# A change to a kernel

A Trainium2 kernel in raw Bass. Each change is traced through the code before it is run; then its result is given, and at the end why.

## The inputs

From the reference program:

~~~python
kernel_name = 'mk_adj_ffn_d4_adj_r2_86b6fa'
~~~

The reference program's inputs, by name, type and shape:

~~~text
x: float32 [1354, 256]
adj: float32 [1354, 1354]
L0_gnn_W: float32 [256, 256]
L0_gnn_b: float32 [256]
L0_ffn_Wg: float32 [256, 8]
L0_ffn_W1: float32 [8, 256, 512]
L0_ffn_b1: float32 [8, 512]
L0_ffn_W2: float32 [8, 512, 256]
L0_ffn_b2: float32 [8, 256]
L1_ffn_gate_w: float32 [8, 256]
L1_ffn_gate_b: float32 [8]
L1_ffn_sw1: float32 [2, 1024, 256]
L1_ffn_sb1: float32 [2, 1024]
L1_ffn_sw2: float32 [2, 256, 1024]
L1_ffn_sb2: float32 [2, 256]
L1_ffn_rw1: float32 [8, 1024, 256]
L1_ffn_rb1: float32 [8, 1024]
L1_ffn_rw2: float32 [8, 256, 1024]
L1_ffn_rb2: float32 [8, 256]
L2_gnn_W_node: float32 [256, 256]
L2_gnn_b_node: float32 [256]
L2_gnn_K: float32 [4, 256, 256]
L2_gnn_A_self: float32 [4, 256]
L2_gnn_A_neigh: float32 [4, 256]
L2_ffn_in_proj_w: float32 [1024, 256]
L2_ffn_conv_w: float32 [512, 1, 4]
L2_ffn_conv_b: float32 [512]
L2_ffn_x_proj_w: float32 [48, 512]
L2_ffn_dt_proj_w: float32 [512, 16]
L2_ffn_dt_proj_b: float32 [512]
L2_ffn_A_log: float32 [512, 16]
L2_ffn_D_skip: float32 [512]
L2_ffn_out_proj_w: float32 [256, 512]
L2_ffn_moe_w1: float32 [2, 512, 256]
L2_ffn_moe_b1: float32 [2, 512]
L2_ffn_moe_w2: float32 [2, 256, 512]
L2_ffn_moe_b2: float32 [2, 256]
L3_gnn_W_sa: float32 [256, 256]
L3_gnn_a_sa: float32 [1, 512]
L3_gnn_W_gcnb: float32 [256, 256]
L3_gnn_b_gcnb: float32 [256]
L3_gnn_Wa: float32 [1, 512]
L3_gnn_ba: float32 [1]
L3_gnn_Wb: float32 [1, 512]
L3_gnn_bb: float32 [1]
L3_ffn_Wr: float32 [256, 8]
L3_ffn_W1: float32 [8, 256, 1024]
L3_ffn_b1: float32 [8, 1024]
L3_ffn_W2: float32 [8, 1024, 256]
L3_ffn_b2: float32 [8, 256]
~~~

## The kernel

This version passes the check below. Parts that the changes do not touch are left out, as marked.

~~~python
from contextlib import ExitStack
import concourse.bass as bass
from concourse import mybir
F32 = mybir.dt.float32
F16 = mybir.dt.float16
ALU = mybir.AluOpType
ACT = mybir.ActivationFunctionType
AX_X = mybir.AxisListType.X
P = 128
N = 1354
D = 256
KD = D // P
NT = -(-N // P)
LAST = N - (NT - 1) * P
CW = 512
NC = -(-N // CW)
TPC = CW // P
XC = D + 4
DI = 512
DB = DI // P
DS = 16
DR = 16
TAPS = 4
VB = 2
MW = 452
MN = NC * MW
EPS = 1e-5
NEG = -10000000000.0
H_BANKS, Y_BANKS = 4, 2
CHUNK_W = [min(CW, N - c * CW) for c in range(NC)]
CHUNK_T = [range(c * TPC, min((c + 1) * TPC, NT)) for c in range(NC)]
def rows(t):
    return P if t < NT - 1 else LAST
FFN = {"f0": (8, 4), "f1": (10, 8), "f2": (2, 4), "f3": (8, 8)}
T_ITEMS = KD * NC
STAGES = [
# ... lines 37 to 57 left out
Y_END = _y
LOADS0 = {"f0": 0, "f1": 8, "f2": 18, "f3": 20}
XS, WS, HS = 256.0, 256.0, 64.0
PIECE = 1024
PIECES = {k: 2 * fb * KD * P // PIECE for k, (_, fb) in FFN.items()}
PIECE0, ITEM0 = {}, {}
# ... lines 64 to 68 left out
LN = {n: i for i, n in enumerate(["g0", "f0", "g1", "f1", "g2", "m_a", "m_b", "f2", "g3", "f3"])}
GROUPS = [range(0, 2 * TPC), range(2 * TPC, NT)]
GROUP_C = [range(0, 2), range(2, NC)]
J_GROUPS = [(0, 6), (6, NT)]
def ln_count(ln, g):
    if ln in ("m_a", "m_b"):
        return 2 * LN["m_a"] + 2 * g + (1 if ln == "m_a" else 2)
    return 2 * LN[ln] + g + 1
GATE = {"f0": 0, "f1": 1, "f3": 2}
DMA = 16
def build(nc, a, out):
    ctx = ExitStack()
    with ctx:
        def sb(name, shape):
            return ctx.enter_context(nc.sbuf_tensor(name, shape, F32))
        def sb16(name, shape):
            return ctx.enter_context(nc.sbuf_tensor(name, shape, F16))
        def sem(name):
            return ctx.enter_context(nc.semaphore(name))
        x = sb("x", [P, NT, D])
        xn = sb("xn", [P, NT, XC])
        xT = sb("xT", [P, KD * NT * P])
# ... lines 91 to 95 left out
        work = sb("work", [P, 2 * NT * CW])
        V = sb("V", [P, NT * XC])
# ... lines 98 to 101 left out
        before = sb("before", [P, 64])
# ... lines 103 to 135 left out
        adj3 = adjT[:, :].rearrange("p (j n) -> p j n", j=NT)
        V3 = V[:, :].rearrange("p (j n) -> p j n", j=NT)
        block3 = [work[:, h * NT * CW:(h + 1) * NT * CW].rearrange("p (j n) -> p j n", j=NT) for h in range(2)]
        hT = {fb: [[work[:, h * fb * CW:(h + 1) * fb * CW].bitcast(F16)[:, q * fb * CW:(q + 1) * fb * CW]
                    .rearrange("p (f n) -> p f n", f=fb) for q in range(2)] for h in range(2)] for fb in (4, 8)}
        x16 = [work[:, 8192:8192 + KD * NT * P].bitcast(F16)[:, q * KD * NT * P:(q + 1) * KD * NT * P]
               .rearrange("p (k n) -> p k n", k=KD) for q in range(2)]
        hraw = xn[:, :, :].rearrange("p t n -> p (t n)")[:, 0:4 * CW].rearrange("p (r n) -> p r n", r=4)
        cnt = work[:, 4096:4096 + N]
        mxp = work[:, 4096 + N:4096 + 2 * N]
        cmp = [V[:, N + 704 * i:N + 704 * (i + 1)] for i in range(2)]
        nB = V[:, 0:N]
        g0w = gw[:, 0:KD * D].rearrange("p (k n) -> p k n", k=KD)
        g2n = gw[:, 0:KD * D].rearrange("p (k n) -> p k n", k=KD)
        spare = block3[1].rearrange("p j n -> p (j n)")
        g2k = spare[:, 3072:3072 + 4 * KD * D].rearrange("p (h k n) -> p h k n", h=4, k=KD)
        g3r = spare[:, 0:KD * XC].rearrange("p (k n) -> p k n", k=KD)
        g3l = spare[:, 520:520 + KD * XC].rearrange("p (k n) -> p k n", k=KD)
        g3t = spare[:, 1040:1040 + KD * D].rearrange("p (k n) -> p k n", k=KD)
        g3a = spare[:, 1552:1552 + 4].rearrange("p (k n) -> p k n", k=KD)
        uT3 = spare[:, 0:3072].rearrange("p (k n) -> p k n", k=KD)
        xs = adjT[:, 0:DB * MN].rearrange("p (d n) -> p d n", d=DB)
        o = DB * MN
        delta, u, zg = [adjT[:, o + i * DB * MW:o + (i + 1) * DB * MW].rearrange("p (d n) -> p d n", d=DB)
                        for i in range(3)]
# ... lines 161 to 178 left out
        XB = xT[:, 0:NT * D].rearrange("p (j n) -> p j n", j=NT)
        psH = [ctx.enter_context(nc.psum_tensor(f"psH{i}", [P, 512], F32)) for i in range(H_BANKS)]
        psY = [ctx.enter_context(nc.psum_tensor(f"psY{i}", [P, 512], F32)) for i in range(Y_BANKS)]
        psM = [ctx.enter_context(nc.psum_tensor(f"psM{i}", [P, 512], F32)) for i in range(2)]
# ... lines 183 to 199 left out
        h_hi = sem("h_hi")
        h_split = sem("h_split")
# ... lines 202 to 205 left out
        chain = sem("chain")
        ln_var = sem("ln_var")
        ln_std = sem("ln_std")
        ln_out = sem("ln_out")
# ... lines 210 to 221 left out
        blk_exp = sem("blk_exp")
        blk = sem("blk")
# ... lines 224 to 255 left out
            def load_expert(stage_, e, slot, q):
                k, n = stage_[1], PIECES[stage_]
                fb = FFN[stage_][1]
                sp.dma_start(b1[:, slot, 0:fb], a[f"b1_{k}"][bass.ds(e, 1)].rearrange("a p f -> (a p) f")).then_inc(b_in[slot], DMA)
                sp.dma_start(b2[:, slot, :], a[f"b2_{k}"][bass.ds(e, 1)].broadcast_to([P, D])).then_inc(b_in[slot], DMA)
                for i in range(n):
                    w = a[f"w{1 + i // (n // 2)}_{k}"][bass.ds(e, 1)].rearrange("a p f -> (a p) f")
                    o_ = i % (n // 2) * PIECE
                    sp.wait_ge(w_split, q + (i + 1))
                    sp.dma_start(stage[:, i % 2, :], w[:, o_:o_ + PIECE]).then_inc(st_in[i % 2], DMA)
            def load_first(stage_, before_stage):
                for s in range(2):
                    if before_stage:
                        n = FFN[before_stage][0]
                        sp.wait_ge(y_used, Y_BANKS + Y0[before_stage] + NT * (n - 1 + s))
                    load_expert(stage_, s, s, PIECE0[stage_] + s * PIECES[stage_])
            def load_rest(stage_):
                n = FFN[stage_][0]
                with sp.Fori(1, n // 2) as pair:
                    for s in range(2):
                        sp.wait_ge(y_used, pair * 2 * NT + (Y_BANKS + Y0[stage_] + NT * (s - 1)))
                        load_expert(stage_, pair * 2 + s, s, pair * (2 * PIECES[stage_]) + (PIECE0[stage_] + s * PIECES[stage_]))
# ... lines 278 to 289 left out
        def _(pool):
# ... lines 291 to 300 left out
            pool.wait_ge(part_done, 1)
            pool.wait_ge(y_used, Y_BANKS + Y0["f0"])
            pool.partition_all_reduce(nB, cnt, P, bass.bass_isa.ReduceOp.add).then_inc(all_done, 1)
            pool.partition_all_reduce(row[:, 0:N], mxp, P, bass.bass_isa.ReduceOp.max).then_inc(all_done, 1)
            pool.dma_start(g2n, a["g2n"]).then_inc(gw_in, DMA)
            pool.wait_ge(y_used, Y_BANKS + Y0["g2"])
            pool.dma_start(g2k, a["g2k"]).then_inc(gk_in, DMA)
            pool.wait_ge(blk_exp, 2 * NC)
            for dst, key in ((mwin, "mwin"), (mwx, "mwx"), (mwdt, "mwdt"), (mwo, "mwo")):
                pool.dma_start(dst, a[key]).then_inc(mw_in, DMA)
            pool.sem_inc(m_hcp, 2)
            mul = nc.gpsimd.tensor_tensor
            def every(ap):
                return ap.rearrange("p (o n) -> p o n", o=1).broadcast_to([P, DB - VB, MW])
# ... lines 315 to 317 left out
                def times_b(n):
                    pool.wait_ge(m_bcs, c * DS + (n + 3))
                    if n >= 2:
                        pool.wait_ge(m_h, c * DS + (n - 1))
                    mul(dBx[n % 2][:, VB:DB, :], u[:, VB:DB, :], every(Bs[n % 4]), ALU.mult).then_inc(m_db, 1)
# ... lines 323 to 334 left out
            for dst, key in ((g3t, "g3t"), (g3a, "g3a"), (g3l[:, :, 0:D + 2], "g3l"), (g3r[:, :, 0:D], "g3sa"),
                             (g3r[:, :, D + 2:D + 4], "g3x")):
                pool.dma_start(dst, a[key]).then_inc(gw_in, DMA)
            pool.wait_ge(adj_again, DMA)
        @block.tensor
        def _(pe):
            pe.sem_inc(y_done, 1)
            pe.wait_ge(ident_in, DMA)
            def transposes(src, stage, ln):
                i = H0[stage]
                for g, chunks in enumerate(GROUP_C):
                    pe.wait_ge(ln_out, ln_count(ln, g))
                    for c in chunks:
                        for k in range(KD):
                            pe.wait_ge(h_used, i + 1)
                            for n, t in enumerate(CHUNK_T[c]):
                                last = nc.tensor.transpose(psH[i % H_BANKS][:, n * P:(n + 1) * P],
                                                           src[:, t, k * P:(k + 1) * P], ident[:, :])
                            last.then_inc(h_done, 1)
                            i += 1
                pe.wait_ge(h_used, H_BANKS + i)
            def gate_logits(stage):
                g = GATE[stage]
                for t in range(NT):
                    for k in range(KD):
                        last = nc.tensor.matmul(psM[0][:, t * 8:(t + 1) * 8], xT3[:, k, t * P:(t + 1) * P],
                                                wgate[:, g, k, :], start=(k == 0), stop=(k == KD - 1))
                last.then_inc(g_done, 1)
            def ffn(stage):
                experts, fb = FFN[stage]
                h0, y0, i0 = H0[stage], Y0[stage], ITEM0[stage]
                per_h, per_y, per_w = 2 * NC * fb, 2 * NT, 2 * PIECES[stage]
                parts = ((0, 0), (0, 1), (1, 0))
                pe.wait_ge(x_split, X_SPLIT0[stage] + 1)
                def body(pair):
                    def hidden(s, c):
                        for f in range(fb):
                            i = (s * NC + c) * fb + f
                            pe.wait_ge(h_used, pair * per_h + (h0 + i + 1))
                            for k in range(KD):
                                for wq, xq in parts:
                                    last = nc.tensor.matmul(psH[(h0 + i) % H_BANKS][:, 0:CHUNK_W[c]],
                                                            wparts[:, s, 0, wq, (k * fb + f) * P:(k * fb + f + 1) * P],
                                                            x16[xq][:, k, c * CW:c * CW + CHUNK_W[c]],
                                                            start=(k == wq == xq == 0), stop=(k == KD - 1 and wq == 1))
                            last.then_inc(h_done, 1)
                    def output(s, c):
                        pe.wait_ge(h_split, pair * (per_h // 2) + (2 + (i0 + (s * NC + c + 1) * fb) // 2))
                        for n, t in enumerate(CHUNK_T[c]):
                            i = s * NT + t
                            pe.wait_ge(y_used, pair * per_y + (y0 + i + 1))
                            for f in range(fb):
                                for hq, wq in parts:
                                    last = nc.tensor.matmul(psY[(y0 + i) % Y_BANKS][0:rows(t), 0:D],
                                                            hT[fb][(s * NC + c) % 2][hq][:, f, n * P:n * P + rows(t)],
                                                            wparts[:, s, 1, wq, f * D:(f + 1) * D],
                                                            start=(f == hq == wq == 0), stop=(f == fb - 1 and hq == 1))
                            last.then_inc(y_done, 1)
                    order = [(s, c) for s in range(2) for c in range(NC)]
                    for n, (s, c) in enumerate(order):
                        if c == 0:
                            pe.wait_ge(w_split, pair * per_w + (2 + PIECE0[stage] + s * PIECES[stage] + PIECES[stage] // 2))
                        hidden(s, c)
                        if c == 0:
                            pe.wait_ge(w_split, pair * per_w + (2 + PIECE0[stage] + (s + 1) * PIECES[stage]))
                        if n:
                            output(*order[n - 1])
                    output(*order[-1])
                if experts > 2:
                    with pe.Fori(0, experts // 2 - 1) as pair:
                        body(pair)
                body(experts // 2 - 1)
            def attend(y, tiles, src, off, values, cols, built=None, before=0):
                for t in tiles:
                    pe.wait_ge(y_used, y + 1)
                    for j in range(NT):
                        if built is not None and t == tiles[0] and j in (J_GROUPS[0][0], J_GROUPS[1][0]):
                            pe.wait_ge(built, before + 1 + (j > 0))
                        last = nc.tensor.matmul(psY[y % Y_BANKS][0:rows(t), 0:cols],
                                                src[0:rows(j), j, t * P - off:t * P - off + rows(t)],
                                                values[0:rows(j), j, 0:cols], start=(j == 0), stop=(j == NT - 1))
                    last.then_inc(y_done, 1)
                    y += 1
                return y
            def project(y, src3, w3, blocks, cols):
                for t in range(NT):
                    pe.wait_ge(y_used, y + 1)
                    for k in range(blocks):
                        last = nc.tensor.matmul(psY[y % Y_BANKS][0:rows(t), 0:cols], src3[:, k, t * P:t * P + rows(t)],
                                                w3[:, k, 0:cols], start=(k == 0), stop=(k == blocks - 1))
                    last.then_inc(y_done, 1)
                    y += 1
                return y
            transposes(xn, "g0", "g0")
            pe.wait_ge(ones_set, 1)
            for j in range(NT):
                pe.wait_ge(adj_in[j], DMA)
                for t in range(NT):
                    last = nc.tensor.matmul(psM[1][0:rows(t), t:t + 1], adj3[0:rows(j), j, t * P:t * P + rows(t)], ones[0:rows(j), 0:1],
                                            start=(j == t == 0), stop=(j == t == NT - 1), skip_group_check=True)
            last.then_inc(deg_done, 1)
            pe.wait_ge(g0_in, DMA)
            y = project(Y0["g0"], xT3, g0w, KD, D)
            pe.wait_ge(v_ready, 1)
            attend(y, range(NT), adj3, 0, V3, D)
            transposes(xn, "t_f0", "f0")
            pe.wait_ge(const_in, DMA * N_CONST)
            gate_logits("f0")
            ffn("f0")
            pe.wait_ge(ln_out, 2 * LN["g1"] + 2)
            y = Y0["g1"]
            for c in range(NC):
                y = attend(y, CHUNK_T[c], block3[c % 2], c * CW, xn, D + 1, blk, 2 * c)
            transposes(V3, "t_f1", "f1")
            gate_logits("f1")
            ffn("f1")
            transposes(xn, "g2", "g2")
            pe.wait_ge(gw_in, DMA)
            i = H0["g2"] + T_ITEMS
            for k2 in range(KD):
                for c in range(NC):
                    pe.wait_ge(h_used, i + 1)
                    for k in range(KD):
                        last = nc.tensor.matmul(psH[i % H_BANKS][:, 0:CHUNK_W[c]], g2n[:, k, k2 * P:(k2 + 1) * P],
                                                xT3[:, k, c * CW:c * CW + CHUNK_W[c]], start=(k == 0), stop=(k == KD - 1))
                    last.then_inc(h_done, 1)
                    i += 1
            pe.wait_ge(h_used, H_BANKS + i)
            pe.wait_ge(kmean, 1)
            y = project(Y0["g2"], uT3, g2k[:, 0], KD, D)
            pe.wait_ge(v_ready, 2)
            for c in range(NC):
                y = attend(y, CHUNK_T[c], block3[c % 2], c * CW, V3, D + 1, blk_exp, 2 * c)
            transposes(xh, "mamba_in", "m_b")
            pe.wait_ge(mw_in, 4 * DMA)
            i = H0["mamba_in"] + T_ITEMS
            for d in range(DB):
                for c in range(NC):
                    pe.wait_ge(h_used, i + 1)
                    for k in range(KD):
                        last = nc.tensor.matmul(psH[i % H_BANKS][:, 0:MW], mwin[:, k, d * P:(d + 1) * P],
                                                xT3[:, k, c * MW:(c + 1) * MW], start=(k == 0), stop=(k == KD - 1))
                    last.then_inc(h_done, 1)
                    i += 1
            pe.wait_ge(xs_ready, DB)
# ... lines 480 to 505 left out
                def spread(n):
                    pe.wait_ge(m_bcs, c * DS + (n + 1))
                    nc.tensor.matmul(psB[n % 2][:, 0:MW], ident[0:48, DR + n:DR + n + 1].broadcast_to([48, P]),
                                     dbcc[:, :], start=True, stop=True)
                    nc.tensor.matmul(psC[n % 2][:, 0:MW], ident[0:48, DR + DS + n:DR + DS + n + 1].broadcast_to([48, P]),
                                     dbcc[:, :], start=True, stop=True).then_inc(m_bc, 1)
# ... lines 512 to 534 left out
            pe.wait_ge(a_used, 1)
            i = H0["g3"] + T_ITEMS
            for c in range(NC):
                pe.wait_ge(h_used, i + 1)
                for k in range(KD):
                    last = nc.tensor.matmul(psH[i % H_BANKS][:, 0:CHUNK_W[c]], g3r[:, k, D:D + 1].broadcast_to([P, P]),
                                            xT3[:, k, c * CW:c * CW + CHUNK_W[c]], start=(k == 0), stop=(k == KD - 1))
                last.then_inc(h_done, 1)
                i += 1
            y = project(y, xT3, g3r, KD, XC)
            pe.wait_ge(v_ready, 3)
            pe.wait_ge(adj_again, DMA)
            y = attend(y, range(NT), adj3, 0, V3, D + 2)
            for c in range(NC):
                y = attend(y, CHUNK_T[c], block3[c % 2], c * CW, xn, D + 1, blk, 2 * (NC + c))
            transposes(V3, "t_f3", "f3")
            gate_logits("f3")
            ffn("f3")
        @block.scalar
        def _(act):
            act.sem_inc(h_used, H_BANKS)
            act.sem_inc(m_bcs, 2)
            n_own = [0]
            def own(ins):
                n_own[0] += 1
                ins.then_inc(act_chain, 1)
                act.wait_ge(act_chain, n_own[0])
            def ln_root(ln, groups=(0, 1)):
                for g in groups:
                    i = slice(GROUPS[g][0], GROUPS[g][-1] + 1)
                    act.wait_ge(ln_var, ln_count(ln, g))
                    nc.scalar.activation(std[:, i], var[:, i], ACT.Sqrt).then_inc(ln_std, 1)
            def take(i, dst, width, func=ACT.Copy, rows_=P, **kw):
                act.wait_ge(h_done, i + 1)
                nc.scalar.activation(dst, psH[i % H_BANKS][0:rows_, 0:width], func, **kw).then_inc(h_used, 1)
            def take_transposes(stage, split=False):
                i = H0[stage]
                for c in range(NC):
                    for k in range(KD):
                        w = len(CHUNK_T[c]) * P
                        if split:
                            act.wait_ge(h_done, i + 1)
                            last = nc.scalar.activation(x16[0][:, k, c * CW:c * CW + w], psH[i % H_BANKS][:, 0:w], ACT.Copy, scale=XS)
                            last.then_inc(x_hi, 1)
                        take(i, xT3[:, k, c * CW:c * CW + w], w)
                        i += 1
            def weights_hi(stage_, pair, e, i):
                n = PIECES[stage_]
                q = PIECE0[stage_] + e * n + i
                act.wait_ge(st_in[i % 2], pair * (n * DMA) + (q // 2 + 1) * DMA)
                dst = wparts[:, e % 2, i // (n // 2), 0, i % (n // 2) * PIECE:(i % (n // 2) + 1) * PIECE]
                nc.scalar.activation(dst, stage[:, i % 2, :], ACT.Copy, scale=WS).then_inc(w_hi, 1)
            def first_weights_hi(stage_, half):
                for i in range(2 * half, min(2 * half + 2, PIECES[stage_])):
                    weights_hi(stage_, 0, 0, i)
            def gate_exp(stage, scale):
                act.wait_ge(g_shift, GATE[stage] + 1)
                nc.scalar.activation(pr[:, :, :], lg[:, :, :], ACT.Exp, scale=scale).then_inc(g_exp, 1)
            def ffn(stage_, func, middle=None):
                experts, fb = FFN[stage_]
                h0, i0 = H0[stage_], ITEM0[stage_]
                def body(pair, last_pair):
                    for s in range(2):
                        act.wait_ge(b_in[s], pair * (2 * DMA) + 2 * DMA * (LOADS0[stage_] // 2 + 1))
                        for c in range(NC):
                            for f in range(fb):
                                i = (s * NC + c) * fb + f
                                if f % 2 == 0:
                                    act.wait_ge(h_split, pair * (NC * fb) + ((i0 + i) // 2 + 1))
                                act.wait_ge(h_done, pair * (2 * NC * fb) + (h0 + i + 1))
                                nc.scalar.activation(hraw[:, (i0 + i) % 4, 0:CHUNK_W[c]], psH[(h0 + i) % H_BANKS][:, 0:CHUNK_W[c]],
                                                     func, bias=b1[:, s, f:f + 1], scale=1.0 / (XS * WS)).then_inc(h_used, 1)
                                if f == 1:
                                    s2, c2 = divmod(s * NC + c - 2, NC)
                                    act.wait_ge(y_done, pair * (2 * NT) + (Y0[stage_] + s2 * NT + CHUNK_T[c2][-1] + 2))
                                if f % 2 == 1:
                                    act.wait_ge(h_used, pair * (2 * NC * fb) + (H_BANKS + h0 + i + 1))
                                    j = (i0 + i) % 4 - 1
                                    nc.scalar.activation(hT[fb][(s * NC + c) % 2][0][:, f - 1:f + 1, 0:CHUNK_W[c]],
                                                         hraw[:, j:j + 2, 0:CHUNK_W[c]], ACT.Copy, scale=HS).then_inc(h_hi, 1)
                            if c == 1 and not (s == 1 and last_pair):
                                for i in range(PIECES[stage_]):
                                    weights_hi(stage_, pair, s + 1, i)
                if experts > 2:
                    with act.Fori(0, experts // 2 - 1) as pair:
                        body(pair, False)
                if middle:
                    middle()
                body(experts // 2 - 1, True)
# ... lines 624 to 631 left out
            gate_exp("f0", 1.0)
            def head_norms():
                act.wait_ge(all_done, 1)
                nc.scalar.activation(nB, nB, ACT.Sqrt).then_inc(cnt_root, 1)
            ffn("f0", ACT.Gelu_apprx_tanh, head_norms)
            ln_root("g1")
# ... lines 638 to 650 left out
            for c in range(NC):
                for g, (j0, j1) in enumerate(J_GROUPS):
                    act.wait_ge(blk_raw, 2 * c + g + 1)
                    b = block3[c % 2][:, j0:j1, 0:CHUNK_W[c]]
                    nc.scalar.activation(b, b, ACT.Exp).then_inc(blk_exp, 1)
            for g in (0, 1):
                ln_root("m_a", (g,))
# ... lines 658 to 662 left out
            def silu_of(d):
                act.wait_ge(conv_done, d + 1)
                nc.scalar.activation(xs[:, d, :], cacc[d % 2], ACT.Silu, bias=mcb[:, d:d + 1]).then_inc(xs_ready, 1)
# ... lines 666 to 679 left out
            PER = 4
# ... lines 681 to 696 left out
                def take_bc(n):
                    act.wait_ge(m_bc, c * DS + (n + 1))
                    if n >= 4:
                        act.wait_ge(m_hc, c * DS + (n - 1))
                        act.wait_ge(m_hcp, c * DS + (n - 1))
                    nc.scalar.activation(Bs[n % 4], psB[n % 2][:, 0:MW], ACT.Copy)
                    nc.scalar.activation(Cs[n % 4], psC[n % 2][:, 0:MW], ACT.Copy).then_inc(m_bcs, 1)
# ... lines 704 to 734 left out
            act.wait_ge(fin_ready, 1)
            nc.scalar.activation(XB[:, 0:2 * TPC, :], XB[:, 0:2 * TPC, :], ACT.Sigmoid).then_inc(fin_sig, 1)
            ln_root("f3", (0,))
            act.wait_ge(fin_ready, 2)
# ... lines 739 to 746 left out
        def _(dve):
# ... lines 748 to 753 left out
            tt, ts, stt = nc.vector.tensor_tensor, nc.vector.tensor_scalar, nc.vector.scalar_tensor_tensor
            def own(ins):
                n_own[0] += 1
                ins.then_inc(chain, 1)
                dve.wait_ge(chain, n_own[0])
            def ln_stats(src, g):
                i = slice(GROUPS[g][0], GROUPS[g][-1] + 1)
                for t in GROUPS[g]:
                    last = nc.vector.bn_stats(st[:, t, :], src[:, t, 0:D])
                own(last)
                for t in GROUPS[g]:
                    last = nc.vector.bn_aggr(mv[:, t, :], st[:, t, :])
                own(last)
                ts(var[:, i], mv[:, i, 1], EPS, None, ALU.add).then_inc(ln_var, 1)
            n_ln = [0]
            def ln_apply(src, dst, g):
                i = slice(GROUPS[g][0], GROUPS[g][-1] + 1)
                n_ln[0] += 1
                dve.wait_ge(ln_std, n_ln[0])
                own(nc.vector.reciprocal(rstd[:, i], std[:, i]))
                for t in GROUPS[g]:
                    last = ts(dst[:, t, 0:D], src[:, t, 0:D], mv[:, t, 0:1], rstd[:, t:t + 1], ALU.subtract, ALU.mult)
                last.then_inc(ln_out, 1)
                dve.wait_ge(ln_out, n_ln[0])
            def layernorm(src, dst):
                for g in (0, 1):
                    ln_stats(src, g)
                    ln_apply(src, dst, g)
            def finish_and_normalise(consume, settled, src, dst):
                for t in GROUPS[0]:
                    consume(t)
                settled(GROUPS[0][-1])
                ln_stats(src, 0)
                consume(GROUPS[1][0])
                ln_apply(src, dst, 0)
                for t in GROUPS[1][1:]:
                    consume(t)
                settled(NT - 1)
                ln_stats(src, 1)
                ln_apply(src, dst, 1)
            def weights_lo(stage_, pair, e, i):
                n = PIECES[stage_]
                dve.wait_ge(w_hi, pair * (2 * n) + (PIECE0[stage_] + e * n + i + 1))
                hi, lo = (wparts[:, e % 2, i // (n // 2), q, i % (n // 2) * PIECE:(i % (n // 2) + 1) * PIECE] for q in range(2))
                stt(lo, stage[:, i % 2, :], WS, hi, ALU.mult, ALU.subtract).then_inc(w_split, 1)
            def first_weights_lo(stage_, half):
                for i in range(2 * half, min(2 * half + 2, PIECES[stage_])):
                    weights_lo(stage_, 0, 0, i)
            def split_x(stage_):
                dve.wait_ge(x_hi, T_ITEMS * (X_SPLIT0[stage_] + 1))
                dve.wait_ge(h_used, H_BANKS + H0["t_" + stage_] + T_ITEMS)
                stt(x16[1], xT3, XS, x16[0], ALU.mult, ALU.subtract).then_inc(x_split, 1)
            def all_taken(stage):
                dve.wait_ge(y_used, Y_BANKS + Y0[stage])
            def wide(ap, n, w):
                return ap.unsqueeze(1).broadcast_to([P, n, w])
            def gating(stage, biased, renorm):
# ... lines 811 to 813 left out
                def per_token(v):
                    return v[:, :].unsqueeze(2).broadcast_to([P, NT, 8])
# ... lines 816 to 819 left out
                own(nc.vector.tensor_reduce(gmx[:, :], lg[:, :, :], AX_X, ALU.max))
                tt(lg[:, :, :], lg[:, :, :], per_token(gmx), ALU.subtract).then_inc(g_shift, 1)
                dve.wait_ge(g_exp, g + 1)
                own(nc.vector.tensor_reduce(gsum[:, :], pr[:, :, :], AX_X, ALU.add))
# ... lines 824 to 827 left out
                pe_ = pr[:, :, :].unsqueeze(3).broadcast_to([P, NT, 8, 8])
                tt(c0, pf, pe_, ALU.is_gt)
                own(tt(c1, pf, pe_, ALU.is_equal))
                c1f = cmp[1].rearrange("p (t e) -> p t e", e=64)
                own(tt(c1f, c1f, wide(before[:, :], NT, 64), ALU.mult))
                own(tt(cmp[0], cmp[0], cmp[1], ALU.add))
                own(nc.vector.tensor_reduce(rank[:, :, :], c0, AX_X, ALU.add))
                own(stt(gates[:, :, 0:8], rank[:, :, :], 2.0, pr[:, :, :], ALU.is_lt, ALU.mult))
                if renorm:
                    own(nc.vector.tensor_reduce(gsum[:, :], gates[:, :, 0:8], AX_X, ALU.add))
                    own(nc.vector.reciprocal(gsum[:, :], gsum[:, :]))
                    own(tt(gates[:, :, 0:8], gates[:, :, 0:8], per_token(gsum), ALU.mult))
            def ffn(stage_, tail, middle=None):
                experts, fb = FFN[stage_]
                y0, h0, i0 = Y0[stage_], H0[stage_], ITEM0[stage_]
                own(ts(gates_s[:, :, :], gates[:, :, :], 1.0 / (HS * WS), None, ALU.mult))
                def body(pair, last_pair):
                    def gate(g, s, t):
                        return g[0:rows(t), t, bass.ds(pair * 2 + s, 1)]
                    def split(s, c):
                        w = CHUNK_W[c]
                        for f in range(0, fb, 2):
                            i = (s * NC + c) * fb + f
                            raw = hraw[:, (i0 + i) % 4:(i0 + i) % 4 + 2, 0:w]
                            hi, lo = (hT[fb][(s * NC + c) % 2][q][:, f:f + 2, 0:w] for q in range(2))
                            dve.wait_ge(h_hi, pair * (NC * fb) + ((i0 + i) // 2 + 1))
                            stt(lo, raw, HS, hi, ALU.mult, ALU.subtract).then_inc(h_split, 1)
                    def add_bias(s, t):
                        i = s * NT + t
                        if t == 0:
                            dve.wait_ge(b_in[s], pair * (2 * DMA) + 2 * DMA * (LOADS0[stage_] // 2 + 1))
                        dve.wait_ge(y_used, pair * (2 * NT) + (Y_BANKS + y0 + i - NT + 1))
                        stt(x[0:rows(t), t, :], b2[0:rows(t), s, :], gate(gates, s, t), x[0:rows(t), t, :],
                            ALU.mult, ALU.add).then_inc(b_added, 1)
                    def add_product(s, t):
                        i = s * NT + t
                        dve.wait_ge(b_added, pair * (2 * NT) + (LOADS0[stage_] * NT + i + 1))
                        dve.wait_ge(y_done, pair * (2 * NT) + (y0 + i + 2))
                        stt(x[0:rows(t), t, :], psY[(y0 + i) % Y_BANKS][0:rows(t), 0:D], gate(gates_s, s, t), x[0:rows(t), t, :],
                            ALU.mult, ALU.add).then_inc(y_used, 1)
                        if t < PIECES[stage_] and not (s == 1 and last_pair):
                            weights_lo(stage_, pair, s + 1, t)
                    def add_both(t):
                        add_bias(1, t)
                        add_product(1, t)
                    order = [(s, c) for s in range(2) for c in range(NC)]
                    for n, (s, c) in enumerate(order):
                        s1, c1 = order[n - 1]
                        added = CHUNK_T[c1] if n and not (last_pair and n == len(order) - 1) else ()
                        for t in added:
                            add_bias(s1, t)
                        split(s, c)
                        for t in added:
                            add_product(s1, t)
                    if last_pair:
                        tail(add_both, lambda t: dve.wait_ge(y_used, Y_BANKS + y0 + (experts - 1) * NT + t + 1))
                    else:
                        for add in (add_bias, add_product):
                            for t in CHUNK_T[NC - 1]:
                                add(1, t)
                if experts > 2:
                    with dve.Fori(0, experts // 2 - 1) as pair:
                        body(pair, False)
                if middle:
                    middle()
                body(experts // 2 - 1, True)
# ... lines 894 to 910 left out
            own(nc.vector.tensor_copy(deg[0:LAST, NT - 1:NT], psM[1][0:LAST, NT - 1:NT]))
            ts(dinv[:, :], deg[:, :], 1e-35, None, ALU.max).then_inc(deg_max, 1)
            dve.wait_ge(deg_root, 1)
            own(nc.vector.reciprocal(dinv[:, :], dsq[:, :]))
            own(stt(dinv[:, :], deg[:, :], 0.0, dinv[:, :], ALU.is_gt, ALU.mult))
            y = Y0["g0"]
            for t in range(NT):
                dve.wait_ge(y_done, y + 2)
                ts(V3[0:rows(t), t, 0:D], psY[y % Y_BANKS][0:rows(t), 0:D], dinv[0:rows(t), t:t + 1], None, ALU.mult).then_inc(y_used, 1)
                y += 1
            dve.wait_ge(y_used, Y_BANKS + y)
# ... lines 922 to 924 left out
            def take0(t):
                r, y = rows(t), y_g0 + t
                dve.wait_ge(y_done, y + 2)
                stt(tmp[0:r, t % 2, :], psY[y % Y_BANKS][0:r, 0:D], dinv[0:r, t:t + 1], bias0[0:r, :], ALU.mult, ALU.add).then_inc(y_used, 1)
                dve.wait_ge(y_used, Y_BANKS + y + 1)
                own(stt(x[0:r, t, :], tmp[0:r, t % 2, :], 0.0, x[0:r, t, :], ALU.max, ALU.add))
# ... lines 931 to 933 left out
            gating("f0", False, False)
            def normalise_x(add, settled):
                done = TPC
                def consume(t):
                    if t >= done:
                        add(t)
                finish_and_normalise(consume, settled, x, xn)
            def head_norms():
                dve.wait_ge(all_done, 2)
                dve.wait_ge(cnt_root, 1)
                own(ts(nB, nB, 1e-12, None, ALU.max))
                own(nc.vector.reciprocal(nB, nB))
            ffn("f0", normalise_x, head_norms)
            own(nc.vector.memset(xn[:, :, D:XC], 1.0))
            def block1(c):
                w = CHUNK_W[c]
                for j0, j1 in J_GROUPS:
                    b, av = block3[c % 2][:, j0:j1, 0:w], adj3[:, j0:j1, c * CW:c * CW + w]
                    own(stt(b, av, 0.0, wide(nB[:, c * CW:c * CW + w], j1 - j0, w), ALU.is_gt, ALU.mult))
                    tt(b, b, av, ALU.add).then_inc(blk, 1)
            def take1(t):
                r, y = rows(t), Y0["g1"] + t
                if t == TPC:
                    block1(2)
                    first_weights_lo("f1", 0)
                dve.wait_ge(y_done, y + 2)
                own(nc.vector.reciprocal(rc[0:r, t % 2, 0:1], psY[y % Y_BANKS][0:r, D:D + 1]))
                stt(x[0:r, t, :], psY[y % Y_BANKS][0:r, 0:D], rc[0:r, t % 2, 0:1], x[0:r, t, :], ALU.mult, ALU.add).then_inc(y_used, 1)
            block1(0)
            block1(1)
            finish_and_normalise(take1, lambda t: dve.wait_ge(y_used, Y_BANKS + Y0["g1"] + t + 1), x, V3)
            split_x("f1")
            first_weights_lo("f1", 1)
            gating("f1", True, False)
            ffn("f1", normalise_x)
            dve.wait_ge(gk_in, DMA)
            own(tt(g2k[:, 0], g2k[:, 0], g2k[:, 1], ALU.add))
            own(tt(g2k[:, 0], g2k[:, 0], g2k[:, 2], ALU.add))
            own(tt(g2k[:, 0], g2k[:, 0], g2k[:, 3], ALU.add))
            ts(g2k[:, 0], g2k[:, 0], 0.25, None, ALU.mult).then_inc(kmean, 1)
            own(ts(row[:, 0:N], row[:, 0:N], -1.0, 1.0, ALU.mult, ALU.add))
            own(ts(row[:, 0:N], row[:, 0:N], NEG, None, ALU.mult))
            def block2(c):
                w = CHUNK_W[c]
                for j0, j1 in J_GROUPS:
                    b = block3[c % 2][:, j0:j1, 0:w]
                    own(ts(b, adj3[:, j0:j1, c * CW:c * CW + w], -1.0, 1.0, ALU.mult, ALU.add))
                    stt(b, b, NEG, wide(row[:, c * CW:c * CW + w], j1 - j0, w), ALU.mult, ALU.subtract).then_inc(blk_raw, 1)
            def take2(t):
                if t == TPC:
                    block2(2)
                r, y = rows(t), Y0["g2"] + NT + t
                dve.wait_ge(y_done, y + 2)
                own(nc.vector.reciprocal(rc[0:r, 0, 0:1], psY[y % Y_BANKS][0:r, D:D + 1]))
                ts(tmp[0:r, 0, :], psY[y % Y_BANKS][0:r, 0:D], rc[0:r, 0, 0:1], 0.0, ALU.mult, ALU.max).then_inc(y_used, 1)
                dve.wait_ge(y_used, Y_BANKS + y + 1)
                own(tt(x[0:r, t, :], tmp[0:r, 0, :], x[0:r, t, :], ALU.add))
# ... lines 991 to 993 left out
            for t in range(NT):
                dve.wait_ge(y_done, y + 2)
                nc.vector.tensor_copy(V3[0:rows(t), t, 0:D], psY[y % Y_BANKS][0:rows(t), 0:D]).then_inc(y_used, 1)
                y += 1
            dve.wait_ge(y_used, Y_BANKS + y)
# ... lines 999 to 1017 left out
            for d in range(DB):
# ... lines 1019 to 1023 left out
                for k in range(1, TAPS):
# ... lines 1025 to 1027 left out
                    else:
                        ins.then_inc(conv_done, 1)
            dve.wait_ge(w_hi, PIECE0["f2"])
            with dve.Fori(0, NC) as c:
                m = [0]
                def fire(ins):
                    m[0] += 1
                    ins.then_inc(m_chain, 1)
                    return m[0]
                def mown(ins):
                    dve.wait_ge(m_chain, c * M_CHAIN + fire(ins))
                dve.wait_ge(sp_ready, c + 1)
                poly = dBx[0]
# ... lines 1041 to 1045 left out
                def times_b(n):
                    dve.wait_ge(m_bcs, c * DS + (n + 3))
                    return fire(tt(dBx[n % 2][:, 0:VB, :], u[:, 0:VB, :], wide(Bs[n % 4], VB, MW), ALU.mult))
                def scan(n, d):
                    return nc.vector.tensor_tensor_scan(hS[n % 2][:, d, :], dA[n % 2][:, d, :], dBx[n % 2][:, d, :],
                                                        carry[:, n * DB + d:n * DB + d + 1], ALU.mult, ALU.add)
# ... lines 1052 to 1079 left out
            def take_m(t):
                r, y = rows(t), Y0["mamba_out"] + t
                dve.wait_ge(y_done, y + 2)
                tt(xh[0:r, t, :], psY[y % Y_BANKS][0:r, 0:D], xh[0:r, t, :], ALU.add).then_inc(y_used, 1)
# ... lines 1084 to 1107 left out
            def block3_(c):
                w = CHUNK_W[c]
                for j0, j1 in J_GROUPS:
                    b = block3[c % 2][:, j0:j1, 0:w]
                    own(tt(b, wide(row[:, c * CW:c * CW + w], j1 - j0, w), xn[:, j0:j1, D + 1:D + 2].broadcast_to([P, j1 - j0, w]), ALU.add))
                    stt(b, b, 0.01, b, ALU.mult, ALU.max).then_inc(blk_raw, 1)
            def mask3(c):
                w = CHUNK_W[c]
                for g, (j0, j1) in enumerate(J_GROUPS):
                    b = block3[c % 2][:, j0:j1, 0:w]
                    dve.wait_ge(blk_exp, 2 * (NC + c) + g + 1)
                    stt(b, adj3[:, j0:j1, c * CW:c * CW + w], 0.0, b, ALU.not_equal, ALU.mult).then_inc(blk, 1)
            ya = y
            def take_b(tiles):
                for t in tiles:
                    r, y = rows(t), ya + t
                    dve.wait_ge(y_done, y + 2)
                    tt(sig[0:r, t, :], psY[y % Y_BANKS][0:r, D:D + 2], xn[0:r, t, D + 2:D + 4], ALU.add)
                    tt(XB[0:r, t, :], psY[y % Y_BANKS][0:r, 0:D], bias3[0:r, :], ALU.add).then_inc(y_used, 1)
            def take_a(t):
                r, y = rows(t), ya + NT + t
                dve.wait_ge(y_done, y + 2)
                ts(XB[0:r, t, :], XB[0:r, t, :], sig[0:r, t, 1:2], None, ALU.mult)
                own(ts(rc[0:r, t % 2, 0:1], psY[y % Y_BANKS][0:r, D:D + 1], EPS, None, ALU.add))
                own(nc.vector.reciprocal(rc[0:r, t % 2, 1:2], rc[0:r, t % 2, 0:1]))
                own(ts(rc[0:r, t % 2, 0:1], rc[0:r, t % 2, 1:2], sig[0:r, t, 0:1], None, ALU.mult))
                stt(XB[0:r, t, :], psY[y % Y_BANKS][0:r, 0:D], rc[0:r, t % 2, 0:1], XB[0:r, t, :], ALU.mult, ALU.add).then_inc(y_used, 1)
# ... lines 1135 to 1173 left out
            def add_rest(add, settled):
                for t in range(TPC, NT):
                    add(t)
            ffn("f3", add_rest)
N_CONST = 12
LOG1P = (1.0, -0.4999950151678741, 0.33319271342508366, -0.24844369892516138, 0.1911143108072622,
         -0.13674769705756462, 0.07836166802050314, -0.02958850739350184, 0.005253457797072649)
M_CHAIN = len(LOG1P) + 2 + 2 * DS + 1
def kernel(**inputs):
# ... lines 1183 to 1187 left out
    def blocks(w, axis=0):
        return np.moveaxis(w.reshape(w.shape[0] // P, P, *w.shape[1:]), 0, 1)
    def experts(w):
        e, r, n = w.shape
        return w.reshape(e, r // P, P, n).transpose(0, 2, 1, 3).reshape(e, P, r // P * n)
    def hidden_bias(b):
        e, n = b.shape
        return b.reshape(e, n // P, P).transpose(0, 2, 1)
# ... lines 1196 to 1201 left out
    arrays = {
        "x": blocks(xp), "adj": blocks(adj),
        "ident": np.eye(P, dtype=f),         "before": np.tile(np.tril(np.ones((8, 8), f), -1).reshape(1, 64), (P, 1)),
# ... lines 1205 to 1229 left out
    for name, v in arrays.items():
        v = np.ascontiguousarray(v)
        feed[f"in_{name}"] = v
        args[name] = nc.dram_tensor(f"in_{name}", v.shape, F32, kind="ExternalInput").ap()
    out = nc.dram_tensor("out", (N, D), F32, kind="ExternalOutput").ap()
# ... lines 1235 to 1238 left out
~~~

## The check

Each version is built for the chip and then run in the instruction-level simulator with its race detector on. The run must end, and the outputs must be finite and agree with the reference within bounds. A version can fail by a data race, a semaphore race, a deadlock, NaN or inf, wrong values, a read of memory that it has not written, or a refusal by the build. The simulator fills memory that was never written with NaN and refuses most reads of bytes that still belong to an earlier tile.

## Change 1, to the kernel above

~~~diff
--- before.py
+++ after.py
@@ -145,6 +145,8 @@
         mxp = work[:, 4096 + N:4096 + 2 * N]
         cmp = [V[:, N + 704 * i:N + 704 * (i + 1)] for i in range(2)]
         nB = V[:, 0:N]
+        first1 = [xT[:, j * CW:(j + 1) * CW] for j in range(5)] + [V[:, N:N + CW]] \
+            + [work[:, 5632 + i * CW:5632 + (i + 1) * CW] for i in range(5)]
         g0w = gw[:, 0:KD * D].rearrange("p (k n) -> p k n", k=KD)
         g2n = gw[:, 0:KD * D].rearrange("p (k n) -> p k n", k=KD)
         spare = block3[1].rearrange("p j n -> p (j n)")
@@ -404,14 +406,16 @@
                     with pe.Fori(0, experts // 2 - 1) as pair:
                         body(pair)
                 body(experts // 2 - 1)
-            def attend(y, tiles, src, off, values, cols, built=None, before=0):
+            def attend(y, tiles, src, off, values, cols, built=None, before=0, normalised=None):
                 for t in tiles:
                     pe.wait_ge(y_used, y + 1)
                     for j in range(NT):
                         if built is not None and t == tiles[0] and j in (J_GROUPS[0][0], J_GROUPS[1][0]):
                             pe.wait_ge(built, before + 1 + (j > 0))
+                        if normalised is not None and t == tiles[0] and j in (GROUPS[0][0], GROUPS[1][0]):
+                            pe.wait_ge(ln_out, normalised + 1 + (j > 0))
                         last = nc.tensor.matmul(psY[y % Y_BANKS][0:rows(t), 0:cols],
-                                                src[0:rows(j), j, t * P - off:t * P - off + rows(t)],
+                                                src(j)[0:rows(j), t * P - off:t * P - off + rows(t)],
                                                 values[0:rows(j), j, 0:cols], start=(j == 0), stop=(j == NT - 1))
                     last.then_inc(y_done, 1)
                     y += 1
@@ -436,15 +440,15 @@
             pe.wait_ge(g0_in, DMA)
             y = project(Y0["g0"], xT3, g0w, KD, D)
             pe.wait_ge(v_ready, 1)
-            attend(y, range(NT), adj3, 0, V3, D)
+            attend(y, range(NT), lambda j: adj3[:, j, :], 0, V3, D)
             transposes(xn, "t_f0", "f0")
             pe.wait_ge(const_in, DMA * N_CONST)
             gate_logits("f0")
             ffn("f0")
-            pe.wait_ge(ln_out, 2 * LN["g1"] + 2)
             y = Y0["g1"]
             for c in range(NC):
-                y = attend(y, CHUNK_T[c], block3[c % 2], c * CW, xn, D + 1, blk, 2 * c)
+                y = attend(y, CHUNK_T[c], lambda j: block3[(c + 1) % 2][:, j, :] if c else first1[j], c * CW, xn, D + 1, blk, 2 * c,
+                           2 * LN["g1"] if c == 0 else None)
             transposes(V3, "t_f1", "f1")
             gate_logits("f1")
             ffn("f1")
@@ -464,7 +468,7 @@
             y = project(Y0["g2"], uT3, g2k[:, 0], KD, D)
             pe.wait_ge(v_ready, 2)
             for c in range(NC):
-                y = attend(y, CHUNK_T[c], block3[c % 2], c * CW, V3, D + 1, blk_exp, 2 * c)
+                y = attend(y, CHUNK_T[c], lambda j: block3[c % 2][:, j, :], c * CW, V3, D + 1, blk_exp, 2 * c)
             transposes(xh, "mamba_in", "m_b")
             pe.wait_ge(mw_in, 4 * DMA)
             i = H0["mamba_in"] + T_ITEMS
@@ -544,9 +548,9 @@
             y = project(y, xT3, g3r, KD, XC)
             pe.wait_ge(v_ready, 3)
             pe.wait_ge(adj_again, DMA)
-            y = attend(y, range(NT), adj3, 0, V3, D + 2)
+            y = attend(y, range(NT), lambda j: adj3[:, j, :], 0, V3, D + 2)
             for c in range(NC):
-                y = attend(y, CHUNK_T[c], block3[c % 2], c * CW, xn, D + 1, blk, 2 * (NC + c))
+                y = attend(y, CHUNK_T[c], lambda j: block3[c % 2][:, j, :], c * CW, xn, D + 1, blk, 2 * (NC + c))
             transposes(V3, "t_f3", "f3")
             gate_logits("f3")
             ffn("f3")
@@ -837,7 +841,7 @@
                     own(nc.vector.tensor_reduce(gsum[:, :], gates[:, :, 0:8], AX_X, ALU.add))
                     own(nc.vector.reciprocal(gsum[:, :], gsum[:, :]))
                     own(tt(gates[:, :, 0:8], gates[:, :, 0:8], per_token(gsum), ALU.mult))
-            def ffn(stage_, tail, middle=None):
+            def ffn(stage_, tail, middle=None, between=None):
                 experts, fb = FFN[stage_]
                 y0, h0, i0 = Y0[stage_], H0[stage_], ITEM0[stage_]
                 own(ts(gates_s[:, :, :], gates[:, :, :], 1.0 / (HS * WS), None, ALU.mult))
@@ -852,6 +856,8 @@
                             hi, lo = (hT[fb][(s * NC + c) % 2][q][:, f:f + 2, 0:w] for q in range(2))
                             dve.wait_ge(h_hi, pair * (NC * fb) + ((i0 + i) // 2 + 1))
                             stt(lo, raw, HS, hi, ALU.mult, ALU.subtract).then_inc(h_split, 1)
+                            if last_pair and between:
+                                between(i // 2)
                     def add_bias(s, t):
                         i = s * NT + t
                         if t == 0:
@@ -943,24 +949,33 @@
                 dve.wait_ge(cnt_root, 1)
                 own(ts(nB, nB, 1e-12, None, ALU.max))
                 own(nc.vector.reciprocal(nB, nB))
-            ffn("f0", normalise_x, head_norms)
-            own(nc.vector.memset(xn[:, :, D:XC], 1.0))
-            def block1(c):
-                w = CHUNK_W[c]
-                for j0, j1 in J_GROUPS:
-                    b, av = block3[c % 2][:, j0:j1, 0:w], adj3[:, j0:j1, c * CW:c * CW + w]
-                    own(stt(b, av, 0.0, wide(nB[:, c * CW:c * CW + w], j1 - j0, w), ALU.is_gt, ALU.mult))
-                    tt(b, b, av, ALU.add).then_inc(blk, 1)
+            def block1(dst, av, w, c, n):
+                own(stt(dst, av, 0.0, wide(nB[:, c * CW:c * CW + w], n, w), ALU.is_gt, ALU.mult))
+                return tt(dst, dst, av, ALU.add)
+            def first_block1(j):
+                if j < NT:
+                    ins = block1(first1[j].rearrange("p (o n) -> p o n", o=1), adj3[:, j:j + 1, 0:CW], CW, 0, 1)
+                    if j + 1 in (J_GROUPS[0][1], J_GROUPS[1][1]):
+                        ins.then_inc(blk, 1)
+            def normalise_x0(add, settled):
+                dve.wait_ge(h_split, 2 + ITEM0["f1"] // 2)
+                own(nc.vector.memset(xn[:, :, D:XC], 1.0))
+                normalise_x(add, settled)
+            ffn("f0", normalise_x0, head_norms, first_block1)
+            def part1(c, g):
+                w, (j0, j1) = CHUNK_W[c], J_GROUPS[g]
+                block1(block3[(c + 1) % 2][:, j0:j1, 0:w], adj3[:, j0:j1, c * CW:c * CW + w], w, c, j1 - j0).then_inc(blk, 1)
             def take1(t):
                 r, y = rows(t), Y0["g1"] + t
-                if t == TPC:
-                    block1(2)
+                if t < 2:
+                    part1(1, t)
+                elif TPC <= t < TPC + 2:
+                    part1(2, t - TPC)
+                elif t == TPC + 2:
                     first_weights_lo("f1", 0)
                 dve.wait_ge(y_done, y + 2)
                 own(nc.vector.reciprocal(rc[0:r, t % 2, 0:1], psY[y % Y_BANKS][0:r, D:D + 1]))
                 stt(x[0:r, t, :], psY[y % Y_BANKS][0:r, 0:D], rc[0:r, t % 2, 0:1], x[0:r, t, :], ALU.mult, ALU.add).then_inc(y_used, 1)
-            block1(0)
-            block1(1)
             finish_and_normalise(take1, lambda t: dve.wait_ge(y_used, Y_BANKS + Y0["g1"] + t + 1), x, V3)
             split_x("f1")
             first_weights_lo("f1", 1)
~~~

### Trace

**1. Hunks.**
- `first1`: 11 blocks [128,512]. j=0..4 lie in `xT`, j=5 in `V[:, 1354:1866]`, j=6..10 in `work[:, 5632:8192]`.
- `attend`: `src` becomes a callable, and there is a new wait on `ln_out` through `normalised`.
- Calls: g0, g2 and g3 are wrapped in lambdas. g1 drops `pe.wait_ge(ln_out, 2 * LN["g1"] + 2)`, reads `first1` for c=0, and reads `block3[(c + 1) % 2]` for c=1,2.
- DVE `ffn`: a `between(i // 2)` hook after each split of the last pair.
- g1 on DVE: `block1` becomes a helper. `first_block1` runs inside f0, the memset of `xn` moves ahead of the normalisation, and `part1` runs at t=0,1,4,5. `first_weights_lo("f1", 0)` moves to t=6.

**2. Constants.** NT=11, LAST=74, NC=3, widths 512, 512, 330, tiles 0-3, 4-7, 8-10. `xT` has 2816 columns and `first1[4]` ends at 2560. `V` has 11*260=2860 columns. `work` has 11264. Nothing is out of bounds and no tensor is added.

**3. Trips of `between`.** For f0, fb=4 and i = (s*3+c)*4+f with f in 0,2. The values i//2 run 0,1,...,11. `if j < NT` drops 11, so blocks 0..10 are each built once. `blk` rises at j=5 (to 1) and at j=10 (to 2). `own` counts statically; is it ever traced in a Fori? `if last_pair and between` is false in the looped body, so it is not.

**4. Is `nB` final at j=0?** `middle()` runs before the last body. `head_norms` waits `all_done` 2 and `cnt_root` 1, then owns both the max and the reciprocal. It is final.

**5. Is the `work` region free at j=6?** f0's `hT[4]` occupies work[0:4096]. `x16` starts at 8192, exactly where `first1[10]` ends. `mxp` is work[5450:6804] and overlaps blocks 6..8; its reader is Pool's second `partition_all_reduce`, whose increment brings `all_done` to 2. `dve.wait_ge(all_done, 2)` precedes the last body, so that read is over.

**6. Is `xT` free at j=0?** Its f0 readers are `gate_logits` on PE and `split_x` on DVE. FFN matmuls read `x16`. The gate's own wait is in a part of `gating` that is left out, but DVE has already waited for `y_done` of six f0 experts, issued after the gate matmuls. The Trainium skill's TensorE page states that MATMULs start and complete in program order, so the gate reads are done. ACT's `xT` writes were covered by `h_used` in `split_x`; its f0 call is not printed, but `x_split`, which PE needs for f0, comes from nowhere else.

**7. Is `V[:, 1354:1866]` free at j=5?** It shares bytes with `cmp[0]`, used by DVE inside `gating("f0")`, which precedes `ffn`. It is disjoint from `nB` (0:1354).

**8. Operands.** `dst`, `av` and `wide(nB[:, 0:512], 1, 512)` are all [128,1,512] fp32 in SBUF. `tt(dst, dst, av)` follows an owned `stt`, so the read-after-write has its wait. Only blocks 5 and 10 increment `blk`; does that publish the intermediate adds? ScalarE/VectorE queues are strict FIFO, and after each add but the last comes a later owned `stt`. Start partitions are all 0, so there is also the DRAIN between starts. The increment of block 5's add follows the adds for 0..4 through those waits and a pipeline flush.

**9. Memset of `xn[:, :, D:XC]`.** `hraw` is the first 2048 flattened columns of `xn`, crossing these columns in tiles 0..7. Could a split still read them? The new wait is 2+ITEM0["f1"]//2. f0 has 8*3*4=96 items, so 50; PE's last f0 wait is 3*12+2+12=50, the same. All splits are complete. ACT's reads of `hraw` precede `h_hi`, which each split awaited. DVE alone raises `h_split` for splits and they all come earlier in its stream, so there is no self-deadlock.

**10. Does PE see the ones?** The memset is owned before `ln_apply` group 0, which raises `ln_out`. `2 * LN["g1"]`=4: PE waits 5 at j=0 and 6 at j=8. `ln_count("g1",0)`=5 and group 1 gives 6. Groups start at 0 and 8, so every `values` tile is covered, and the removed wait for 6 is recovered at j=8. For `blk`: 1 at j=0, 2 at j=6.

**11. Earlier start of PE against the f0 tail.** With `ln_out`=5, PE may fill a psY bank while DVE still takes f0 tiles 9 and 10. `pe.wait_ge(y_used, y + 1)` with two initial credits requires tile y-2 taken, so the bank in use is not the one being read. PE then holds at j=8 until group 1 is normalised; DVE needs f0 `y_done` values already issued and ACT's `ln_std`, and neither waits for g1 work on PE, so no cycle arises.

**12. `part1` values.** t=0 and 1 write block3[0] = work[0:5632], `blk` 3 and 4. PE chunk 1 waits 3 and 4. Old contents: `hT`, whose PE reads ended with the last f0 `y_done`; `cnt` and part of `mxp`, whose Pool reads ended with `all_done`. `first1` starts at 5632, so chunk 0 reads are not hit. t=4 and 5 write block3[1] = work[5632:11264], `blk` 5 and 6.

**13. Does t=4 overwrite live blocks 6..10?** Their readers are PE tiles 0..3. `take1(3)` executed `dve.wait_ge(y_done, y + 2)`, which with the initial credit means tile 3 finished. f0's `x16` readers are finished too. The lines hold at t=4; t=5 is later still. PE tile 4 needs `blk` 4, given at t=1; tile 8 needs 6, given at t=5. No deadlock.

**14. Chunk 2 now sits over `x16` (8192..11008).** ACT's `take_transposes(split=True)` writes it after `h_done` of the f1 transposes, issued behind tiles 8..10. In-order PE completion covers those reads; it covers `first1` in `xT` likewise. `split_x` waits for all `x_hi`. Pool's `g2k` load into `spare` waits for `y_used` at g2, later still.

**15. `V3` as output.** Group 0 of `ln_apply` writes V[0:2080], over `nB` and `first1[5]`, after `take1(8)`. `nB` was last read at t=5 and block 5 at PE tile 3, both closed.

**16. Remaining counts.** `blk` totals 6 after g1, matching g3's 2*(NC+c). `first_weights_lo` at t=6 waits `w_hi` from ACT; part of ACT's stream there is left out, but its printed need is `st_in`, and nothing DVE does at t=4..6 other than these pieces changes. The lambdas are called inside the same `c` trip; t*P-off stays inside 512, last slice 256..330.

**17. Weighing.** No fault was found. The riskiest access is `first1[6..10]` being overwritten at t=4; it is closed by `take1(3)`'s `y_done` wait. Next is the moved memset over `hraw`, closed by the `h_split` wait of 50. Residual risk lies in unseen lines using `xT` or `work` during f0. The forecast is that the version passes.

Verdict before the run: it passes the check (chance of passing: 88 in 100).

### Result

The version passed the check.

## Why change 1 passed

A near version failed with a data race:

~~~text
RaceCondition: Single-core race (core 0)
WRITE(xn) without proper synchronization with prior op READ(xn) which is DVE instruction #402, but this WRITE is only synchronized with DVE instructions through #400.
Prior Instruction I-10654 : DVE TensorScalarPtr wait:S[h_hi]>=48 out=[dt.float16@work_set+7168:[[22528, 128], [512, 2], [1, 330]]] in=[dt.float32@xn_set+1024:[[2860, 128], [512, 2], [1, 330]], 64, dt.float16@work_set+5120:[[22528, 128], [512, 2], [1, 330]]] op0=AluOpType.mult reverse0=False op1=AluOpType.subtract reverse1=False apply_transpose=False is_tensor_scalar_addr=False is_scalar_tensor_tensor=True is_tensor_tensor_scan=False negate_second_output=False  update:S[h_split]++1
[cut]
~~~

From that version to this one:

~~~diff
--- before.py
+++ after.py
@@ -959,4 +959,5 @@
                         ins.then_inc(blk, 1)
             def normalise_x0(add, settled):
+                dve.wait_ge(h_split, 2 + ITEM0["f1"] // 2)
                 own(nc.vector.memset(xn[:, :, D:XC], 1.0))
                 normalise_x(add, settled)
~~~

The weak place is the moved `own(nc.vector.memset(xn[:, :, D:XC], 1.0))`. `hraw` is the first 2048 flattened columns of `xn`. The last f0 split (s=1, c=2, f=2) reads columns 1024 to 1353 and 1536 to 1865, and the memset writes 1036-1039, 1296-1299, 1556-1559 and 1816-1819 among them.

After that split, `between(11)` builds nothing, because `if j < NT` fails. The last semaphore wait that covers a DVE instruction is therefore the `own` inside block 10. The traced order is: split f=0, owned `stt`, `tt`, split f=2. This fits the message: the write is synchronized through #400 (likely the owned `stt`), while the read is #402, the split with `S[h_hi]>=48`.

`dve.wait_ge(h_split, 2 + ITEM0["f1"] // 2)` is 2 + 96/2 = 50, the value reached only when all 48 splits are complete. It is the single line by which the near version differs.

The rule fits the message: an earlier DVE read must be covered by a wait or an explicit drain before a later DVE instruction's write of the same bytes, and program order does not count. Before the change the memset stood after `ffn("f0", ...)`, behind the owned steps and `ln_out` waits of the tail.

On a chip. No chip run of this version is shown, and a pass in the simulator leaves that open.

The trace in hindsight. The forecast was right. Step 9 decided it, with 50 recounted correctly. The pass also supports steps 12 to 15 on the reuse of `work`, `xT` and `V`.

Step 8 is false: "Start partitions are all 0, so there is also the DRAIN between starts". By the Trainium skill's VectorE page, an instruction here, where the operands of all DVE instructions start in the same quadrant, is not held and starts earlier, so "a pipeline flush" is no support either. What orders the adds is the in-order queue with the later owned `stt`.

Step 9 is false in "crossing these columns in tiles 0..7": tile 7's are 2076 to 2079, beyond 2047, so the tiles are 0..6.

Steps 6 and 16 leaned on left-out lines of `gating` and of ACT's stream; the pass settles both for the simulator.

To carry over. When a write is moved ahead of a stage's tail, find the last instruction on the same engine that reads those bytes through any alias, and check that a wait or an explicit drain covers that very instruction, not the one or two before it.
